# Mamba block with adaptive layer norm, selective scan and gated residual

A Trainium2 kernel in raw Bass, and a series of changes to it. Each change is traced through the code, then its result is given.

Behind each engine's setup, the builder gives every piece of work a position through `put`, sorts `order`, and each engine then emits its own entries in that order, ordered against the others only by semaphores. For each of the `N * C` units of a batch, ACT makes `d_a` and most of `v_buf`, PE transposes `v_buf` into `dbu_ps`, DVE scans into `h`, Pool multiplies into the `prod` ring, and PE adds the product into `y_ps` `LAG` positions later. The other stages share the two `work_ps` banks; a stage that reuses a bank waits on the `taken` count of the stage found by `before`, and the next batch's `prologue`, this batch's `z` and the last batch's `epilogue` are interleaved with the units. The offset tables of four go with `KT` and `C` at 4, and with `N` at 16 a window of `U` is 64 positions. `DC` is at most 3, because step 0 of `in`, at `at + 4 - 0.9 * (DC - 1)`, waits for the last `xt`, at `at + DC - 1`, and must stand behind it on PE.

## The inputs

The reference program's inputs, by name, type and shape:

~~~text
x: float32 [4, 512, 256]
cond_2048: float32 [4, 512]
L0_cond_ln_g: float32 [256]
L0_cond_ln_b: float32 [256]
L0_cond_ada_w: float32 [768, 512]
L0_cond_ada_b: float32 [768]
L0_cond_in_proj_w: float32 [1024, 256]
L0_cond_conv_w: float32 [512, 4]
L0_cond_conv_b: float32 [512]
L0_cond_x_proj_w: float32 [96, 512]
L0_cond_dt_proj_w: float32 [512, 64]
L0_cond_dt_proj_b: float32 [512]
L0_cond_A_log: float32 [512, 16]
L0_cond_D_param: float32 [512]
L0_cond_out_proj_w: float32 [256, 512]
~~~

## The kernel

This version passes the check below.

~~~python
import concourse.bass as bass
from concourse import mybir
from contextlib import ExitStack
def mamba_block(nc, x_rows, x_cols, c_cols, vectors, ada_w, in_x_w, in_z_w, x_proj_w, dt_proj_w, out_w, out_cols):
    F32 = mybir.dt.float32
    ALU = mybir.AluOpType
    ACT = mybir.ActivationFunctionType
    P = 128
    BATCHES, T, D = x_rows.shape
    DC = D // P
    KT = T // P
    DI = in_x_w.shape[2]
    C = DI // P
    E_DBL = x_proj_w.shape[2]
    R = dt_proj_w.shape[0] - 1
    N = (E_DBL - R) // 2
    TAPS = 4
    CC = c_cols.shape[1]
    EA = ada_w.shape[2] // P
    EPS = 1e-5
    U = N * C
    at = {}
    col = 0
    for name, width in (("ln_g", DC), ("ln_b", DC), ("ada_b", EA), ("conv_w", C * TAPS), ("conv_b", C),
                        ("d_param", C), ("a_log", C * N)):
        at[name] = col
        col += width
    VCOLS = col
    LAG = 4
    RA, RH, RP = 4, 4, LAG + 2
    RV, RC = 3, 5
    DVE_V = (7, 9, 12, 14)
    ctx = ExitStack()
    with ctx:
        def sb(name, shape, dt=F32):
            return ctx.enter_context(nc.sbuf_tensor(name, shape, dt))
        def sem(name):
            return ctx.enter_context(nc.semaphore(name))
        vec = sb("vec", [P, VCOLS])
        w_x = sb("w_x", [P, DC, DI])
        w_z = sb("w_z", [P, DC, DI])
        w_xp = sb("w_xp", [P, C, E_DBL])
        w_dt = sb("w_dt", [R + 1, DI])
        w_out = sb("w_out", [P, C, D])
        ident = sb("ident", [P, P])
        v_buf = sb("v_buf", [P, RV, KT, DI])
        w_ada = v_buf[:].rearrange("p a k d -> p (a k d)")[:, 0:CC * EA * P].rearrange("p (c e) -> p c e", c=CC)
        cond = sb("cond", [P, CC, BATCHES])
        cond_s = sb("cond_s", [P, CC, BATCHES])
        ada = sb("ada", [P, EA, BATCHES])
        ln_scale = sb("ln_scale", [P, DC, BATCHES])
        ln_shift = sb("ln_shift", [P, DC, BATCHES])
        a_exp = sb("a_exp", [P, C * N])
        a_neg = sb("a_neg", [P, C * N])
        x_sb = sb("x_sb", [P, 2, KT, D])
        xt_sb = sb("xt_sb", [P, DC, T])
        stats = sb("stats", [P, KT, 6])
        mean_var = sb("mean_var", [P, KT, 2])
        var_eps = sb("var_eps", [P, KT])
        minus_half = sb("minus_half", [P, KT])
        rstd = sb("rstd", [P, KT])
        xh = sb("xh", [P, KT, D])
        xn = sb("xn", [P, 2, DC, T])
        u = sb("u", [P, C, T])
        dt_rank = sb("dt_rank", [R + 1, T])
        bc = sb("bc", [P, T])
        soft = sb("soft", [P, 2, T])
        dt = sb("dt", [P, 2, C, T])
        dtu = sb("dtu", [P, C, T])
        du = u
        dtu_rows = sb("dtu_rows", [P, 2, KT, DI])
        bc_rows = sb("bc_rows", [P, 2, KT, 2 * N])
        z_rows = sb("z_rows", [P, KT, DI])
        c_rep = sb("c_rep", [P, RC, T])
        d_a = sb("d_a", [P, RA, T])
        h = sb("h", [P, RH, T])
        prod = sb("prod", [P, RP, T])
        yg = sb("yg", [P, KT, DI])
        yg_cols = sb("yg_cols", [P, C, T])
        o_sb = sb("o_sb", [P, DC, T])
        c_dram = nc.dram_tensor("c_dram", [BATCHES, N, T], F32, kind="Internal").ap()
        y_ps = [ctx.enter_context(nc.psum_tensor(f"y_ps{k}", [P, DI], F32)) for k in range(KT)]
        dbu_ps = [ctx.enter_context(nc.psum_tensor(f"dbu_ps{i}", [P, T], F32)) for i in range(2)]
        work_ps = [ctx.enter_context(nc.psum_tensor(f"work_ps{i}", [P, T], F32)) for i in range(2)]
        loaded_c = sem("loaded_c")
        loaded_ada_w = sem("loaded_ada_w")
        loaded_w_x = sem("loaded_w_x")
        loaded_w_z = sem("loaded_w_z")
        loaded_w_xp = sem("loaded_w_xp")
        loaded_w_dt = sem("loaded_w_dt")
        loaded_w_out = sem("loaded_w_out")
        loaded_vec = sem("loaded_vec")
        loaded_x = [sem(f"loaded_x{i}") for i in range(2)]
        loaded_xt = sem("loaded_xt")
        c_stored = sem("c_stored")
        c_loaded = [sem(f"c_loaded{i}") for i in range(RC)]
        out_stored = sem("out_stored")
        ident_zero = sem("ident_zero")
        ident_ready = sem("ident_ready")
        cond_ready = sem("cond_ready")
        ada_mm = sem("ada_mm")
        mod_step = sem("mod_step")
        mod_ready = sem("mod_ready")
        a_exp_ready = sem("a_exp_ready")
        a_ready = sem("a_ready")
        KINDS = {"xt": DC, "in": C, "z": KT, "xp": 1, "dt": C, "bct": 1, "du": KT, "yt": C, "o": DC}
        STEPS = {"in": DC, "z": DC, "xp": C, "o": C}
        made = {k: sem(f"{k}_made") for k in KINDS}
        taken = {k: sem(f"{k}_taken") for k in KINDS}
        dt_ready = taken["dt"]
        ln_step = sem("ln_step")
        rstd_ready = sem("rstd_ready")
        xh_ready = sem("xh_ready")
        tap_ready = sem("tap_ready")
        conv_step = sem("conv_step")
        u_ready = sem("u_ready")
        sp_step = sem("sp_step")
        sp_ready = sem("sp_ready")
        dtu_ready = sem("dtu_ready")
        du_ready = sem("du_ready")
        v_act = sem("v_act")
        v_dve = sem("v_dve")
        da_ready = sem("da_ready")
        dbu_ready = sem("dbu_ready")
        scan_done = sem("scan_done")
        prod_ready = sem("prod_ready")
        sum_done = sem("sum_done")
        gated = sem("gated")
        order = []
        def put(pos, engine, *what):
            order.append((pos, len(order), engine, what))
        bank_of = {}
        AA = 3
        def put_stage(pos, bank, kind, j, b, behind=(("act", AA),)):
            bank_of[kind, j, b] = bank
            for step in range(STEPS.get(kind, 1)):
                put(pos - (STEPS.get(kind, 1) - 1 - step) * 0.9, "pe", kind, j, b, step)
            for engine, lag in behind:
                put(pos + lag, engine, kind, j, b)
        def prologue(at, b):
            put(at - 8, "dve", "stats", 0, b)
            put(at - 7.5, "pool", "rstd", 0, b)
            put(at - 2, "dve", "xh", 0, b)
            for i in range(DC):
                put_stage(at + i, i % 2, "xt", i, b)
            for c in range(C):
                put_stage(at + 4 + 3 * c, c % 2, "in", c, b)
                for delay in range(1, TAPS):
                    put(at + 4 + 3 * c + AA + 1, "dve", "tap", c, b, delay)
            put(at + 22.4, "act", "silu_table", 0, b)
            put(at + 22.6, "act", "silu_u", 0, b)
            put(at + 22.8, "act", "exp_table", 0, b)
            put_stage(at + 25.7, 0, "xp", 0, b, (("act", AA), ("sp", 5)))
            put_stage(at + 29, 1, "bct", 0, b)
            for c in range(C):
                on_pe = at + 29.5 + 3 * c
                put_stage(on_pe, c % 2, "dt", c, b, (("act", AA), ("dve", AA + 1), ("pool", AA + 2)))
                put(at + 54 + c, "dve", "du", c, b)
            for k in range(KT):
                put_stage(at + (49, 52, 52.8, 55.8)[k], k % 2, "du", k, b)
        def z_stage(at, b):
            for k in range(KT):
                put_stage(at + (16, 19, 22, 22.3)[k], k % 2, "z", k, b, ())
                put(at + (22.5 if k < 2 else 22.7), "act", "z", k, b)
            if b + 1 == BATCHES:
                put(at + 22.4, "act", "silu_table", 0, b)
                put(at + 22.8, "act", "exp_table", 0, b)
        def epilogue(at, b):
            for c in range(C):
                put_stage(at + (41.5, 44.5, 45, 48)[c], c % 2, "yt", c, b)
            for i in range(DC):
                put_stage(at + 60 + 3.4 * i, i % 2, "o", i, b, (("dve", 1), ("sp", 2)))
        prologue(-U, 0)
        put(-1, "act", "v", 0, 0)
        for b in range(BATCHES):
            if b + 1 < BATCHES:
                prologue(b * U, b + 1)
            z_stage(b * U, b)
            if b > 0:
                epilogue(b * U, b - 1)
            for n in range(N):
                s = b * N + n
                put(-1 if s < RC else (s - RC + 1) * C + 0.5, "sp", "load_c", b, n)
                for c in range(C):
                    i = s * C + c
                    for engine in ("act", "pe", "dve", "pool"):
                        put(i, engine, "unit", b, n, c)
                    if n == 0 and c == 0:
                        put(i + LAG, "pe", "start", b)
                    put(i + LAG, "pe", "sum", b, n, c)
            put((b + 1) * U - 1 + LAG, "dve", "gate", b)
        epilogue(BATCHES * U, BATCHES - 1)
        order.sort(key=lambda o: o[:2])
        def work_of(engine):
            return [what for _, _, e, what in order if e == engine]
        before = {}
        last = {0: None, 1: None}
        for what in work_of("pe"):
            if what[0] in KINDS and what[3] == 0:
                key = what[:3]
                before[key], last[bank_of[key]] = last[bank_of[key]], key
        def nth(kind, j, b):
            return b * KINDS[kind] + j + 1
        def unit_no(b, n, c):
            return (b * N + n) * C + c
        def v_count(b, n, on_dve):
            per = len(DVE_V) if on_dve else N - len(DVE_V)
            return b * per + sum((m in DVE_V) == on_dve for m in range(n + 1))
        block = ctx.enter_context(nc.Block())
        @block.sync
        def _(sp):
            sp.dma_start(x_sb[:, 0], x_rows[0].rearrange("(k p) d -> p k d", p=P)).then_inc(loaded_x[0], 16)
            sp.dma_start(cond[:], c_cols).then_inc(loaded_c, 16)
            sp.dma_start(vec[:], vectors).then_inc(loaded_vec, 16)
            sp.dma_start(w_x[:], in_x_w).then_inc(loaded_w_x, 16)
            sp.dma_start(w_xp[:], x_proj_w).then_inc(loaded_w_xp, 16)
            sp.dma_start(w_dt[:], dt_proj_w).then_inc(loaded_w_dt, 16)
            sp.dma_start(x_sb[:, 1], x_rows[1].rearrange("(k p) d -> p k d", p=P)).then_inc(loaded_x[1], 16)
            sp.dma_start(w_z[:], in_z_w).then_inc(loaded_w_z, 16)
            sp.dma_start(w_out[:], out_w).then_inc(loaded_w_out, 16)
            sp.dma_start(xt_sb[:], x_cols[0].rearrange("(i p) t -> p i t", p=P)).then_inc(loaded_xt, 16)
            for what in work_of("sp"):
                if what[0] == "xp":
                    b = what[2]
                    sp.wait_ge(taken["xp"], b + 1)
                    sp.dma_start(c_dram[b], bc[R + N:R + 2 * N, :]).then_inc(c_stored, 16)
                    if b + 2 < BATCHES:
                        sp.wait_ge(xh_ready, b + 1)
                        sp.dma_start(x_sb[:, b % 2], x_rows[b + 2].rearrange("(k p) d -> p k d", p=P)).then_inc(loaded_x[b % 2], 16)
                elif what[0] == "load_c":
                    b, n = what[1:]
                    s = b * N + n
                    sp.wait_ge(c_stored, 16 * (b + 1))
                    if s >= RC:
                        sp.wait_ge(prod_ready, (s - RC + 1) * C)
                    sp.dma_start(c_rep[:, s % RC, :], c_dram[b, n:n + 1, :].broadcast_to([P, T])).then_inc(c_loaded[s % RC], 16)
                elif what[0] == "o":
                    i, b = what[1:]
                    sp.wait_ge(taken["o"], nth("o", i, b))
                    sp.dma_start(out_cols[b, i * P:(i + 1) * P, :], o_sb[:, i, :]).then_inc(out_stored, 16)
                    if i == DC - 1 and b + 1 < BATCHES:
                        sp.dma_start(xt_sb[:], x_cols[b + 1].rearrange("(i p) t -> p i t", p=P)).then_inc(loaded_xt, 16)
            sp.wait_ge(c_stored, 16 * BATCHES)
            sp.wait_ge(out_stored, 16 * DC * BATCHES)
        @block.gpsimd
        def _(pool):
            nc.gpsimd.memset(ident[:], 0.0).then_inc(ident_zero, 1)
            pool.wait_ge(ident_zero, 1)
            nc.gpsimd.affine_select(out=ident[:], in_=ident[:], compare_op=ALU.not_equal, fill=1.0, base=0,
                                    pattern=[[-1, P]], channel_multiplier=1).then_inc(ident_ready, 1)
            nc.gpsimd.memset(minus_half[:], -0.5).then_inc(ident_ready, 1)
            pool.wait_ge(ident_ready, 2)
            nc.gpsimd.memset(dt_rank[R:R + 1, :], 1.0).then_inc(ident_ready, 1)
            pool.wait_ge(ident_ready, 3)
            for what in work_of("pool"):
                if what[0] == "unit":
                    b, n, c = what[1:]
                    i = unit_no(b, n, c)
                    s = b * N + n
                    if c == 0:
                        pool.wait_ge(c_loaded[s % RC], 16 * (s // RC + 1))
                    pool.wait_ge(scan_done, i + 1)
                    if i >= RP:
                        pool.wait_ge(sum_done, i - RP + 1)
                    nc.gpsimd.tensor_tensor(prod[:, i % RP, :], h[:, i % RH, :], c_rep[:, s % RC, :], ALU.mult).then_inc(prod_ready, 1)
                elif what[0] == "rstd":
                    b = what[2]
                    pool.wait_ge(ln_step, 3 * b + 3)
                    nc.gpsimd.tensor_tensor(rstd[:], var_eps[:], minus_half[:], ALU.pow).then_inc(rstd_ready, 1)
                elif what[0] == "dt":
                    c, b = what[1:]
                    pool.wait_ge(dt_ready, nth("dt", c, b))
                    if b > 0:
                        pool.wait_ge(made["du"], nth("du", KT - 1, b - 1))
                    nc.gpsimd.tensor_tensor(dtu[:, c, :], dt[:, b % 2, c, :], u[:, c, :], ALU.mult).then_inc(dtu_ready, 1)
        @block.tensor
        def _(pe):
            pe.wait_ge(ident_ready, 3)
            pe.wait_ge(loaded_ada_w, 16)
            pe.wait_ge(cond_ready, 1)
            for m in range(EA):
                for k in range(CC):
                    last = nc.tensor.matmul(dbu_ps[0][:, m * BATCHES:(m + 1) * BATCHES], lhsT=w_ada[:, k, m * P:(m + 1) * P],
                                            rhs=cond_s[:, k, :], start=(k == 0), stop=(k == CC - 1))
            last.then_inc(ada_mm, 1)
            def stage(kind, j, b, step):
                ps = work_ps[bank_of[kind, j, b]]
                was = before[kind, j, b]
                first, final = step == 0, step == STEPS.get(kind, 1) - 1
                if first and was is not None:
                    pe.wait_ge(taken[was[0]], nth(*was))
                if kind == "xt":
                    pe.wait_ge(xh_ready, b + 1)
                    for k in range(KT):
                        last = nc.tensor.transpose(ps[:, k * P:(k + 1) * P], xh[:, k, j * P:(j + 1) * P], ident[:])
                elif kind == "in":
                    if first:
                        pe.wait_ge(loaded_w_x, 16)
                        pe.wait_ge(taken["xt"], nth("xt", DC - 1, b))
                    last = nc.tensor.matmul(ps[:], lhsT=w_x[:, step, j * P:(j + 1) * P], rhs=xn[:, b % 2, step, :],
                                            start=first, stop=final)
                elif kind == "z":
                    if first:
                        pe.wait_ge(loaded_w_z, 16)
                    last = nc.tensor.matmul(ps[:], lhsT=xn[:, b % 2, step, j * P:(j + 1) * P], rhs=w_z[:, step, :],
                                            start=first, stop=final)
                elif kind == "xp":
                    if first:
                        pe.wait_ge(loaded_w_xp, 16)
                        pe.wait_ge(u_ready, b + 1)
                    last = nc.tensor.matmul(ps[0:E_DBL, :], lhsT=w_xp[:, step, :], rhs=u[:, step, :], start=first, stop=final)
                elif kind == "dt":
                    pe.wait_ge(loaded_w_dt, 16)
                    pe.wait_ge(taken["xp"], nth("xp", 0, b))
                    last = nc.tensor.matmul(ps[:], lhsT=w_dt[:, j * P:(j + 1) * P], rhs=dt_rank[:], start=True, stop=True)
                elif kind == "bct":
                    pe.wait_ge(taken["xp"], nth("xp", 0, b))
                    for k in range(KT):
                        last = nc.tensor.transpose(ps[:, k * 2 * N:(k + 1) * 2 * N], bc[R:E_DBL, k * P:(k + 1) * P],
                                                   ident[R:E_DBL, R:E_DBL])
                elif kind == "du":
                    pe.wait_ge(dtu_ready, nth("dt", C - 1, b))
                    for c in range(C):
                        last = nc.tensor.transpose(ps[:, c * P:(c + 1) * P], dtu[:, c, j * P:(j + 1) * P], ident[:])
                elif kind == "yt":
                    pe.wait_ge(gated, KT * (b + 1))
                    for k in range(KT):
                        last = nc.tensor.transpose(ps[:, k * P:(k + 1) * P], yg[:, k, j * P:(j + 1) * P], ident[:])
                elif kind == "o":
                    if first:
                        pe.wait_ge(loaded_w_out, 16)
                        pe.wait_ge(taken["yt"], nth("yt", C - 1, b))
                    last = nc.tensor.matmul(ps[:], lhsT=w_out[:, step, j * P:(j + 1) * P], rhs=yg_cols[:, step, :],
                                            start=first, stop=final)
                if final:
                    last.then_inc(made[kind], 1)
            for what in work_of("pe"):
                if what[0] in KINDS:
                    stage(*what)
                elif what[0] == "unit":
                    b, n, c = what[1:]
                    i = unit_no(b, n, c)
                    if c == 0:
                        on_dve = n in DVE_V
                        pe.wait_ge(v_dve if on_dve else v_act, v_count(b, n, on_dve))
                    if i == 0:
                        pe.wait_ge(mod_step, 1)
                    if i >= 2:
                        pe.wait_ge(scan_done, i - 1)
                    for k in range(KT):
                        last = nc.tensor.transpose(dbu_ps[i % 2][:, k * P:(k + 1) * P], v_buf[:, (b * N + n) % RV, k, c * P:(c + 1) * P], ident[:])
                    last.then_inc(dbu_ready, 1)
                elif what[0] == "start":
                    b = what[1]
                    pe.wait_ge(du_ready, nth("dt", C - 1, b))
                    for k in range(KT):
                        if b > 0:
                            pe.wait_ge(gated, KT * (b - 1) + k + 1)
                        for c in range(C):
                            nc.tensor.matmul(y_ps[k][:, c * P:(c + 1) * P], lhsT=du[:, c, k * P:(k + 1) * P], rhs=ident[:],
                                             is_transpose=True, start=(c == 0), stop=False, skip_group_check=True)
                elif what[0] == "sum":
                    b, n, c = what[1:]
                    i = unit_no(b, n, c)
                    pe.wait_ge(prod_ready, i + 1)
                    for k in range(KT):
                        last = nc.tensor.matmul(y_ps[k][:, c * P:(c + 1) * P], lhsT=prod[:, i % RP, k * P:(k + 1) * P],
                                                rhs=ident[:], is_transpose=True, start=False,
                                                stop=(n == N - 1 and c == C - 1), skip_group_check=True)
                    last.then_inc(sum_done, 1)
        def scale_by_b(eng, done, b, n, k):
            scale = bc_rows[:, b % 2, k, n:n + 1]
            src, dst = dtu_rows[:, b % 2, k, :], v_buf[:, (b * N + n) % RV, k, :]
            if eng is nc.scalar:
                op = nc.scalar.activation(dst, src, ACT.Copy, scale=scale)
            else:
                op = nc.vector.tensor_scalar(dst, src, scale, None, ALU.mult)
            if k == KT - 1:
                op.then_inc(done, 1)
        def next_v(b, n):
            return (b, n + 1) if n + 1 < N else (b + 1, 0)
        @block.scalar
        def _(act):
            act.dma_start(w_ada, ada_w).then_inc(loaded_ada_w, 16)
            act.wait_ge(loaded_c, 16)
            nc.scalar.activation(cond_s[:], cond[:], ACT.Silu).then_inc(cond_ready, 1)
            nc.scalar.preload_act_table_set("natural_log_exp_and_others")
            act.wait_ge(loaded_vec, 16)
            nc.scalar.activation(a_exp[:], vec[:, at["a_log"]:at["a_log"] + C * N], ACT.Exp).then_inc(a_exp_ready, 1)
            def stage(kind, j, b):
                if kind == "silu_u":
                    for c in range(C):
                        act.wait_ge(taken["in"], nth("in", c, b))
                        last = nc.scalar.activation(u[:, c, :], u[:, c, :], ACT.Silu)
                    last.then_inc(u_ready, 1)
                    return
                if kind in ("silu_table", "exp_table"):
                    nc.scalar.preload_act_table_set("silu_and_others" if kind == "silu_table" else "natural_log_exp_and_others")
                    return
                ps = work_ps[bank_of[kind, j, b]]
                act.wait_ge(made[kind], nth(kind, j, b))
                if kind == "xt":
                    if b == 0 and j == 0:
                        act.wait_ge(mod_ready, 1)
                    if b > 1:
                        act.wait_ge(made["z"], nth("z", KT - 1, b - 2))
                    nc.scalar.activation(xn[:, b % 2, j, :], ps[:], ACT.Identity, scale=ln_scale[:, j, b:b + 1],
                                         bias=ln_shift[:, j, b:b + 1]).then_inc(taken["xt"], 1)
                elif kind == "in":
                    if b > 0:
                        act.wait_ge(sum_done, unit_no(b - 1, 0, 0) + 1)
                    w = at["conv_w"] + j * TAPS + TAPS - 1
                    nc.scalar.activation(u[:, j, :], ps[:], ACT.Identity, scale=vec[:, w:w + 1],
                                         bias=vec[:, at["conv_b"] + j:at["conv_b"] + j + 1]).then_inc(tap_ready, 1)
                elif kind == "z":
                    if b > 0:
                        act.wait_ge(gated, KT * b)
                    nc.scalar.activation(z_rows[:, j, :], ps[:], ACT.Silu).then_inc(taken["z"], 1)
                elif kind == "xp":
                    if b > 0:
                        act.wait_ge(made["dt"], nth("dt", C - 1, b - 1))
                        act.wait_ge(made["bct"], nth("bct", 0, b - 1))
                        act.wait_ge(c_stored, 16 * b)
                    nc.scalar.copy(dt_rank[0:R, :], ps[0:R, :])
                    nc.scalar.copy(bc[R:E_DBL, :], ps[R:E_DBL, :]).then_inc(taken["xp"], 1)
                elif kind == "dt":
                    i = b * C + j
                    if i >= 2:
                        act.wait_ge(dt_ready, i - 1)
                    nc.scalar.activation(soft[:, i % 2, :], ps[:], ACT.Abs).then_inc(sp_step, 1)
                    act.wait_ge(sp_step, 2 * i + 1)
                    nc.scalar.activation(soft[:, i % 2, :], soft[:, i % 2, :], ACT.Exp, scale=-1.0).then_inc(sp_step, 1)
                    act.wait_ge(sp_step, 2 * i + 2)
                    nc.scalar.activation(soft[:, i % 2, :], soft[:, i % 2, :], ACT.Ln, bias=1.0).then_inc(sp_ready, 1)
                elif kind == "bct":
                    if b >= 2:
                        act.wait_ge(v_dve, v_count(b - 2, N - 1, True))
                        act.wait_ge(v_act, v_count(b - 2, N - 1, False))
                    nc.scalar.copy(bc_rows[:, b % 2].rearrange("p k n -> p (k n)"), ps[:, 0:KT * 2 * N]).then_inc(taken["bct"], 1)
                elif kind == "du":
                    if b >= 2:
                        act.wait_ge(v_dve, v_count(b - 2, N - 1, True))
                        act.wait_ge(v_act, v_count(b - 2, N - 1, False))
                    nc.scalar.copy(dtu_rows[:, b % 2, j, :], ps[:]).then_inc(taken["du"], 1)
                elif kind == "yt":
                    if b > 0:
                        act.wait_ge(made["o"], nth("o", DC - 1, b - 1))
                    nc.scalar.copy(yg_cols[:, j, :], ps[:]).then_inc(taken["yt"], 1)
            def v_waits(b, n):
                act.wait_ge(taken["bct"], b + 1)
                act.wait_ge(taken["du"], nth("du", KT - 1, b))
                if b * N + n >= RV:
                    act.wait_ge(dbu_ready, (b * N + n - RV + 1) * C)
                else:
                    act.wait_ge(ada_mm, 1)
            for what in work_of("act"):
                if what[0] not in ("v", "unit"):
                    stage(*what)
                elif what[0] == "v":
                    v_waits(0, 0)
                    for k in range(KT):
                        scale_by_b(nc.scalar, v_act, 0, 0, k)
                elif what[0] == "unit":
                    b, n, c = what[1:]
                    i = unit_no(b, n, c)
                    if i == 0:
                        act.wait_ge(a_ready, 1)
                        act.wait_ge(dt_ready, C)
                    if n == 0 and c == 0:
                        act.wait_ge(dt_ready, nth("dt", C - 1, b))
                    if i >= RA:
                        act.wait_ge(scan_done, i - RA + 1)
                    nc.scalar.activation(d_a[:, i % RA, :], dt[:, b % 2, c, :], ACT.Exp,
                                         scale=a_neg[:, c * N + n:c * N + n + 1]).then_inc(da_ready, 1)
                    nb, nn = next_v(b, n)
                    if nb < BATCHES and nn not in DVE_V:
                        if c == 0:
                            v_waits(nb, nn)
                        scale_by_b(nc.scalar, v_act, nb, nn, c)
        @block.vector
        def _(dve):
            dve.wait_ge(loaded_vec, 16)
            dve.wait_ge(ada_mm, 1)
            ab = vec[:, at["ada_b"]:at["ada_b"] + EA].unsqueeze(2).broadcast_to([P, EA, BATCHES])
            nc.vector.tensor_tensor(ada[:], dbu_ps[0][:, 0:EA * BATCHES].rearrange("p (m b) -> p m b", m=EA), ab,
                                    ALU.add).then_inc(mod_step, 1)
            dve.wait_ge(mod_step, 1)
            g = vec[:, at["ln_g"]:at["ln_g"] + DC].unsqueeze(2).broadcast_to([P, DC, BATCHES])
            lb = vec[:, at["ln_b"]:at["ln_b"] + DC].unsqueeze(2).broadcast_to([P, DC, BATCHES])
            scale, shift = ada[:, DC:2 * DC, :], ada[:, 0:DC, :]
            nc.vector.scalar_tensor_tensor(ln_scale[:], scale, 1.0, g, ALU.add, ALU.mult)
            nc.vector.scalar_tensor_tensor(ln_shift[:], scale, 1.0, lb, ALU.add, ALU.mult).then_inc(mod_step, 1)
            dve.wait_ge(mod_step, 2)
            nc.vector.tensor_tensor(ln_shift[:], ln_shift[:], shift, ALU.add).then_inc(mod_ready, 1)
            dve.wait_ge(a_exp_ready, 1)
            nc.vector.tensor_scalar(a_neg[:], a_exp[:], -1.0, None, ALU.mult).then_inc(a_ready, 1)
            def stage(kind, j, b, delay=0):
                if kind == "stats":
                    dve.wait_ge(loaded_x[b % 2], 16 * (b // 2 + 1))
                    for k in range(KT):
                        last = nc.vector.bn_stats(stats[:, k, :], x_sb[:, b % 2, k, :])
                    last.then_inc(ln_step, 1)
                    dve.wait_ge(ln_step, 3 * b + 1)
                    for k in range(KT):
                        last = nc.vector.bn_aggr(mean_var[:, k, :], stats[:, k, :])
                    last.then_inc(ln_step, 1)
                    dve.wait_ge(ln_step, 3 * b + 2)
                    nc.vector.tensor_scalar(var_eps[:], mean_var[:, :, 1], EPS, None, ALU.add).then_inc(ln_step, 1)
                elif kind == "xh":
                    dve.wait_ge(rstd_ready, b + 1)
                    if b > 0:
                        dve.wait_ge(made["xt"], nth("xt", DC - 1, b - 1))
                    for k in range(KT):
                        last = nc.vector.tensor_scalar(xh[:, k, :], x_sb[:, b % 2, k, :], mean_var[:, k, 0:1],
                                                       rstd[:, k:k + 1], ALU.subtract, ALU.mult)
                    last.then_inc(xh_ready, 1)
                elif kind == "tap":
                    ps = work_ps[bank_of["in", j, b]]
                    if delay == 1:
                        dve.wait_ge(tap_ready, nth("in", j, b))
                    else:
                        dve.wait_ge(conv_step, (TAPS - 2) * (b * C + j) + delay - 1)
                    w = at["conv_w"] + j * TAPS + TAPS - 1 - delay
                    nc.vector.scalar_tensor_tensor(u[:, j, delay:T], ps[:, 0:T - delay], vec[:, w:w + 1], u[:, j, delay:T],
                                                   ALU.mult, ALU.add).then_inc(taken["in"] if delay == TAPS - 1 else conv_step, 1)
                elif kind == "dt":
                    i = b * C + j
                    ps = work_ps[bank_of[kind, j, b]]
                    dve.wait_ge(sp_ready, i + 1)
                    if b >= 2 and j == 0:
                        dve.wait_ge(da_ready, unit_no(b - 2, N - 1, C - 1) + 1)
                    nc.vector.scalar_tensor_tensor(dt[:, b % 2, j, :], ps[:], 0.0, soft[:, i % 2, :], ALU.max,
                                                   ALU.add).then_inc(dt_ready, 1)
                elif kind == "du":
                    dve.wait_ge(dtu_ready, nth("dt", j, b))
                    nc.vector.tensor_scalar(du[:, j, :], u[:, j, :], vec[:, at["d_param"] + j:at["d_param"] + j + 1], None,
                                            ALU.mult).then_inc(du_ready, 1)
                elif kind == "o":
                    ps = work_ps[bank_of[kind, j, b]]
                    dve.wait_ge(made["o"], nth("o", j, b))
                    dve.wait_ge(loaded_xt, 16 * (b + 1))
                    if b > 0:
                        dve.wait_ge(out_stored, 16 * DC * b)
                    nc.vector.scalar_tensor_tensor(o_sb[:, j, :], ps[:], ada[:, 2 * DC + j, b:b + 1], xt_sb[:, j, :],
                                                   ALU.mult, ALU.add).then_inc(taken["o"], 1)
            for what in work_of("dve"):
                if what[0] not in ("unit", "gate"):
                    stage(*what)
                elif what[0] == "unit":
                    b, n, c = what[1:]
                    i = unit_no(b, n, c)
                    dve.wait_ge(dbu_ready, i + 1)
                    dve.wait_ge(da_ready, i + 1)
                    if i >= RH:
                        dve.wait_ge(prod_ready, i - RH + 1)
                    nc.vector.tensor_tensor_scan(h[:, i % RH, :], d_a[:, i % RA, :], dbu_ps[i % 2][:], 0.0, ALU.mult,
                                                 ALU.add).then_inc(scan_done, 1)
                    nb, nn = next_v(b, n)
                    if nb < BATCHES and nn in DVE_V:
                        if c == 0:
                            dve.wait_ge(taken["bct"], nb + 1)
                            dve.wait_ge(taken["du"], nth("du", KT - 1, nb))
                            if nb * N + nn >= RV:
                                dve.wait_ge(dbu_ready, (nb * N + nn - RV + 1) * C)
                            else:
                                dve.wait_ge(ada_mm, 1)
                        scale_by_b(nc.vector, v_dve, nb, nn, c)
                elif what[0] == "gate":
                    b = what[1]
                    dve.wait_ge(sum_done, U * (b + 1))
                    if b > 0:
                        dve.wait_ge(made["yt"], nth("yt", C - 1, b - 1))
                    dve.wait_ge(taken["z"], nth("z", KT - 1, b))
                    for k in range(KT):
                        nc.vector.tensor_tensor(yg[:, k, :], y_ps[k][:], z_rows[:, k, :], ALU.mult).then_inc(gated, 1)
_INS = ["x_rows", "x_cols", "c_cols", "vectors", "ada_w", "in_x_w", "in_z_w", "x_proj_w", "dt_proj_w", "out_w"]
def kernel(**inputs):
    import numpy as np
    import concourse.bacc as bacc
    from concourse import mybir
    from concourse.bass_utils import run_bass_kernel_spmd
    w = {k.removeprefix("L0_cond_"): np.asarray(v) for k, v in inputs.items()}
    P = 128
    def chunks(a):
        return np.ascontiguousarray(np.moveaxis(a.reshape(a.shape[0] // P, P, *a.shape[1:]), 0, 1))
    x = w["x"]
    DI = w["in_proj_w"].shape[0] // 2
    names = ["ln_g", "ln_b", "ada_b", "conv_w", "conv_b", "D_param", "A_log"]
    laid = {
        "x_rows": x,
        "x_cols": x.transpose(0, 2, 1),
        "c_cols": chunks(w["cond_2048"].T),
        "vectors": np.concatenate([chunks(w[n]).reshape(P, -1) for n in names], axis=1),
        "ada_w": chunks(w["ada_w"].T),
        "in_x_w": chunks(w["in_proj_w"][:DI].T),
        "in_z_w": chunks(w["in_proj_w"][DI:].T),
        "x_proj_w": chunks(w["x_proj_w"].T),
        "dt_proj_w": np.concatenate([w["dt_proj_w"].T, w["dt_proj_b"][None, :]], axis=0),
        "out_w": chunks(w["out_proj_w"].T),
    }
    nc = bacc.Bacc("TRN2", target_bir_lowering=False, num_devices=1)
    arrays, args = {}, []
    for name in _INS:
        a = np.ascontiguousarray(laid[name])
        arrays[f"in_{name}"] = a
        args.append(nc.dram_tensor(f"in_{name}", a.shape, mybir.dt.from_np(a.dtype), kind="ExternalInput").ap())
    B, T, D = x.shape
    args.append(nc.dram_tensor("out_cols", (B, D, T), mybir.dt.float32, kind="ExternalOutput").ap())
    mamba_block(nc, *args)
    r = run_bass_kernel_spmd(nc, [arrays], core_ids=[0])
    return np.ascontiguousarray(r.results[0]["out_cols"].transpose(0, 2, 1))
~~~

## The check

Each version is built for the chip and then run in the instruction-level simulator with its race detector on. The run must end, and the outputs must be finite and agree with the reference within bounds. A version can fail by a data race (a PSUM bank conflict among them), a semaphore race, a deadlock, NaN or inf, wrong values, a read of memory that it has not written, or a refusal by the build. The simulator fills memory that was never written with NaN and refuses most reads of bytes that still belong to an earlier tile.

## Change 1, to the kernel above

~~~diff
--- before.py
+++ after.py
@@ -26,7 +26,7 @@
         at[name] = col
         col += width
     VCOLS = col
-    LAG = 4
+    LAG = 5
     RA, RH, RP = 4, 4, LAG + 2
     RV, RC = 3, 5
     DVE_V = (7, 9, 12, 14)
@@ -130,7 +130,7 @@
         def put(pos, engine, *what):
             order.append((pos, len(order), engine, what))
         bank_of = {}
-        AA = 3
+        AA = 2
         def put_stage(pos, bank, kind, j, b, behind=(("act", AA),)):
             bank_of[kind, j, b] = bank
             for step in range(STEPS.get(kind, 1)):
@@ -144,9 +144,9 @@
             for i in range(DC):
                 put_stage(at + i, i % 2, "xt", i, b)
             for c in range(C):
-                put_stage(at + 4 + 3 * c, c % 2, "in", c, b)
+                put_stage(at + 4 + 3.5 * c, c % 2, "in", c, b)
                 for delay in range(1, TAPS):
-                    put(at + 4 + 3 * c + AA + 1, "dve", "tap", c, b, delay)
+                    put(at + 4 + 3.5 * c + AA + 0.5, "dve", "tap", c, b, delay)
             put(at + 22.4, "act", "silu_table", 0, b)
             put(at + 22.6, "act", "silu_u", 0, b)
             put(at + 22.8, "act", "exp_table", 0, b)
~~~

The change raises `LAG` to 5, and `RP` with it, lowers `AA` to 2, spaces the `in` stages 3.5 apart and places their `tap` entries `AA + 0.5` behind. Two things are to be checked: whether ACT's `in` entry can always get its `sum_done` count from the later `start` and `sum`, and whether each reuse of a `work_ps` bank waits on a `taken` count its engines can reach.

ACT's `in` entry for batch b waits for `sum_done` at `unit_no(b - 1, 0, 0) + 1` and stands at `at + 4 + AA`, position 6 of the window of batch b-1. PE has `start` and then the first `sum` at `i + LAG`, position 5. What PE needs up to there stands earlier: unit 4 waits for three scans and for the `v` ACT writes beside units 0 to 3; `start` waits for `gated` from DVE's gate at 4, which waits for the previous window's last `sum`, at 4 on PE. None of it needs ACT beyond 6, so the count arrives.

The last `tap` of each `in` raises `taken["in"]`, at 6.5, 10, 13.5 and 17. The next users of those banks are `in` 2, `in` 3, `z` 0 and `z` 1; with at most three steps, their first steps stand no earlier than 9.2, 12.7, 14.2 and 17.2. `z` 2 and 3, from 20.2, need ACT's `z` entries at 22.5. Unit 22, ahead of these, wants scans 0 to 18, and PE has passed unit 20. Later stages look backwards: `dt` 2 at 35.5 needs DVE's `dt` 0 at 32.5.

Verdict: it passes the check.

Result: the version passed the check.

## Change 2, on top of change 1

~~~diff
--- before.py
+++ after.py
@@ -160,7 +160,7 @@
                 put_stage(at + (49, 52, 52.8, 55.8)[k], k % 2, "du", k, b)
         def z_stage(at, b):
             for k in range(KT):
-                put_stage(at + (16, 19, 22, 22.3)[k], k % 2, "z", k, b, ())
+                put_stage(at + (18, 20.5, 22, 22.3)[k], k % 2, "z", k, b, ())
                 put(at + (22.5 if k < 2 else 22.7), "act", "z", k, b)
             if b + 1 == BATCHES:
                 put(at + 22.4, "act", "silu_table", 0, b)
~~~

The change moves the first two `z` stages of every batch from offsets 16 and 19 to 18 and 20.5 in PE's order. Two things are to be checked: whether the `before` chain still lets each `z` stage follow the last reader of its `work_ps` bank, and whether the third `z` stage's wait on `taken["z"]` can be met by ACT entries that need nothing later from PE.

The `in` stages of batch b+1 stand at 4, 7.5, 11 and 14.5 on banks 0, 1, 0, 1, and `xp` begins at 23. Between them only `z` uses the banks, so `before` gives `z` 0 the key of `in` 2 and `z` 1 that of `in` 3, with waits for `taken["in"]` at 4b+7 and 4b+8. ACT reads each bank first and raises `tap_ready`; the third tap, last in the `conv_step` order, raises `taken["in"]`. DVE has those taps at 13.5 and 17, and the first steps of the two `z` stages stand no earlier than 16.2 and 18.7. Each follows its bank's last reader.

`z` 2 waits for `taken["z"]` at 4b+1, from ACT's entry at 22.5. Ahead of that entry, ACT's unit 22 wants scans 0 to 18. `z` 2 begins no earlier than 20.2, so PE has issued units 0 to 20 and sums to 15. Scan 18 wants product 14, which waits for scan 14 and for sum 7. The entry itself wants `made["z"]` from PE at 18 and `gated` from DVE's gate at 4. Nothing behind `z` 2 on PE is needed, so it proceeds.

Verdict: it passes the check.

Result: the version passed the check.

## Change 3, to the kernel above

~~~diff
--- before.py
+++ after.py
@@ -26,7 +26,7 @@
         at[name] = col
         col += width
     VCOLS = col
-    LAG = 4
+    LAG = 5
     RA, RH, RP = 4, 4, LAG + 2
     RV, RC = 3, 5
     DVE_V = (7, 9, 12, 14)
@@ -81,7 +81,7 @@
         c_dram = nc.dram_tensor("c_dram", [BATCHES, N, T], F32, kind="Internal").ap()
         y_ps = [ctx.enter_context(nc.psum_tensor(f"y_ps{k}", [P, DI], F32)) for k in range(KT)]
         dbu_ps = [ctx.enter_context(nc.psum_tensor(f"dbu_ps{i}", [P, T], F32)) for i in range(2)]
-        work_ps = [ctx.enter_context(nc.psum_tensor(f"work_ps{i}", [P, T], F32)) for i in range(2)]
+        work_ps = [ctx.enter_context(nc.psum_tensor(f"work_ps{i}", [P, T], F32)) for i in range(2)] + y_ps + dbu_ps
         loaded_c = sem("loaded_c")
         loaded_ada_w = sem("loaded_ada_w")
         loaded_w_x = sem("loaded_w_x")
@@ -103,8 +103,8 @@
         mod_ready = sem("mod_ready")
         a_exp_ready = sem("a_exp_ready")
         a_ready = sem("a_ready")
-        KINDS = {"xt": DC, "in": C, "z": KT, "xp": 1, "dt": C, "bct": 1, "du": KT, "yt": C, "o": DC}
-        STEPS = {"in": DC, "z": DC, "xp": C, "o": C}
+        KINDS = {"xt": DC, "in": C, "z": KT, "xp": 1, "dt": C, "bct": 1, "du": KT, "yt": KT, "o": KT}
+        STEPS = {"in": DC, "z": DC, "xp": C, "o": DC}
         made = {k: sem(f"{k}_made") for k in KINDS}
         taken = {k: sem(f"{k}_taken") for k in KINDS}
         dt_ready = taken["dt"]
~~~

The change sets `LAG` to 5, appends `y_ps` and `dbu_ps` to `work_ps`, counts `yt` and `o` by `KT`, and gives `o` `DC` steps. Two things are to be checked: whether the steps of an `o` stage cover every slice of `w_out` and `yg_cols` in the contraction, and whether `nth("o", ...)` agrees with the increments that `made["o"]` and `taken["o"]` receive per batch.

An `o` stage multiplies `w_out[:, step, ...]` by `yg_cols[:, step, :]`, and both hold `C` = 4 slices. `STEPS["o"]` is now `DC`, at most 3, so `final` closes the group early and at least slice 3 is never added. That makes the output wrong but parks no engine; the run stops before any output is compared.

`epilogue` still puts `o` for `i in range(DC)`, and each stage raises `made["o"]` once on PE and `taken["o"]` once on DVE. `nth("o", ...)` now counts `KT` = 4 per batch. Batch 0 agrees, with counts 1 to `DC`. For batch 1's first `o`, DVE waits for `made["o"]` at 0 + 4 + 1 = 5, while PE has raised at most 3 + 1 = 4.

With at least four batches, DVE's entry stands at 128 + 60 + 1 = 189, put ahead of the scan of unit 189, so `scan_done` stays at 189. PE's unit 191 and ACT's unit 193 both wait for 190. The next `o` ends at 191.4, behind PE's unit 191, so `made["o"]` cannot grow. SP waits for `taken["o"]` at 5, which only the parked DVE could raise. The circle is closed.

Verdict: it deadlocks.

Result: the version deadlocked.

~~~text
DeadlockException: Deadlock detected!
simulate(): machine quiescent with 32 timeline(s) still parked — deadlock:
  core 0 I-231: parked on SemWait { wait: SyncWait { sync_type: semaphore, id: 143, ant_name: Some("o_taken"), wait_mode: sem_ge_imm, wait_value: Some(5), wait_reg: None }, receive_overhead_ns: 0 }
  core 0 I-3649: parked on DeviceAcquire { device: Engine { engine: PE, component: WAIT_STAGE }, role: OTHER, parts: DeviceParts { mask: 65535, mode: 0 } }
  core 0 I-3649: parked on SemWait { wait: SyncWait { sync_type: semaphore, id: 158, ant_name: Some("scan_done"), wait_mode: sem_ge_imm, wait_value: Some(190), wait_reg: None }, receive_overhead_ns: 29 }
  core 0 I-3650: parked on DeviceAcquire { device: Engine { engine: PE, component: WAIT_STAGE }, role: OTHER, parts: DeviceParts { mask: 65535, mode: 0 } }
[cut]
~~~
